# A change to a kernel

A Trainium2 kernel in raw Bass. Each change is traced through the code before it is run; then its result is given, and at the end why.

## The inputs

From the reference program:

~~~python
kernel_name = 'mk_gnn_resnorm_d4_gnn_r64_986ae4'
~~~

The reference program's inputs, by name, type and shape:

~~~text
x: float32 [100000, 64]
src: int32 [50000]
dst: int32 [50000]
edge_attr_8: float32 [50000, 8]
edge_type_8: int32 [50000]
edge_weight: float32 [50000]
L0_gnn_basis1: float32 [4, 64, 64]
L0_gnn_coeff1: float32 [8, 4]
L0_gnn_loop_w1: float32 [64, 64]
L0_gnn_bias1: float32 [64]
L0_gnn_basis2: float32 [4, 64, 64]
L0_gnn_coeff2: float32 [8, 4]
L0_gnn_loop_w2: float32 [64, 64]
L0_gnn_bias2: float32 [64]
L1_gnn_pp_W: float32 [64, 64]
L1_gnn_pp_b: float32 [64]
L1_gnn_pi_W1: float32 [128, 64]
L1_gnn_pi_b1: float32 [64]
L1_gnn_pi_W2: float32 [64, 512]
L1_gnn_ii_W: float32 [64, 64]
L1_gnn_ii_b: float32 [64]
L2_gnn_We0: float32 [64, 129]
L2_gnn_be0: float32 [64]
L2_gnn_Wn0: float32 [64, 128]
L2_gnn_bn0: float32 [64]
L2_gnn_We1: float32 [64, 129]
L2_gnn_be1: float32 [64]
L2_gnn_Wn1: float32 [64, 128]
L2_gnn_bn1: float32 [64]
L2_gnn_We2: float32 [64, 129]
L2_gnn_be2: float32 [64]
L2_gnn_Wn2: float32 [64, 128]
L2_gnn_bn2: float32 [64]
L3_gnn_W: float32 [8, 64, 64]
~~~

## The kernel

This version passes the check below. Parts that the changes do not touch are left out, as marked.

~~~python
from collections import namedtuple
from contextlib import ExitStack
import concourse.bass as bass
from concourse import mybir
F32 = mybir.dt.float32
BF16 = mybir.dt.bfloat16
I32 = mybir.dt.int32
ALU = mybir.AluOpType
ACT = mybir.ActivationFunctionType
AX = mybir.AxisListType
P = 128
D = 64
G = 4
W = G * P
K = 16
R = 8
NB = 4
SLOTS = 4
EPS = 1e-5
SLOPE = 0.01
SEED = 6
Group = namedtuple("Group", "n s i")
def build(nc, a, out):
    N = a["x"].shape[0]
    E = a["src"].shape[0]
    Q = -(-E // (2 * W)) * 2
    T = Q * G
# ... lines 28 to 30 left out
    CH = P * K
    FULL = N // CH
    TAILP = (N - FULL * CH) // K
    assert FULL * CH + TAILP * K == N
    CHUNKS = FULL + (TAILP > 0)
# ... lines 36 to 38 left out
    with ctx:
# ... lines 40 to 43 left out
        def dram(name, rows, cols=D):
            return nc.dram_tensor(name, [rows, cols], F32, kind="Internal").ap()
        base1 = dram("base1", N + W)
        base2 = dram("base2", N + W)
        base3 = dram("base3", N + W)
        mlp1 = dram("mlp1", N + W)
        mlp2 = dram("mlp2", N + W)
        mlp3 = dram("mlp3", N + W)
        base4 = dram("base4", N + W)
        p1 = dram("p1", N)
        x2 = dram("x2", N)
        x3 = dram("x3", N)
        rows_dst = dram("rows_dst", T, P)
        rows_src = dram("rows_src", T, P)
        ident = sb("ident", [P, P])
        epst = sb("epst", [P, 1])
        zero = sb("zero", [P, G, D])
        loop1 = sb("loop1", [P, P])
        loop2 = sb("loop2", [P, P])
        ppw = sb("ppw", [P, P])
        wna = [sb(f"wna{l}", [P, P]) for l in range(3)]
# ... lines 65 to 67 left out
        bas1 = sb("bas1", [P, NB, D])
        bas2 = sb("bas2", [P, NB, D])
# ... lines 70 to 75 left out
        bias = {n: sb("b_" + n, [P, D]) for n in names}
# ... lines 77 to 86 left out
        key = {"dst": sb("key_dst", [P, T]), "src": sb("key_src", [P, T])}
        ends = sb("ends", [P, Q, 2, G], I32)
        target = {"dst": sb("target_dst", [P, T], I32), "src": sb("target_src", [P, T], I32)}
        gap = {"dst": sb("gap_dst", [P, T]), "src": sb("gap_src", [P, T])}
# ... lines 91 to 93 left out
        coef1 = sb("coef1", [P, T, NB])
        coef2 = sb("coef2", [P, T, NB])
        coef3 = sb("coef3", [P, T, R])
        rows = [sb(f"rows{s}", [P, W]) for s in range(2)]
        rows2 = [sb(f"rows2{s}", [P, W]) for s in range(2)]
        ramp = sb("ramp", [P, W])
        gidx = [sb(f"gidx{s}", [P, 2, G], I32) for s in range(2)]
        sidx = [sb(f"sidx{s}", [P, G], I32) for s in range(2)]
        X = [sb(f"X{s}", [P, G, 2, D]) for s in range(2)]
        X1 = [x.rearrange("p k e d -> p (k e) d")[:, 0:G, :] for x in X]
# ... lines 104 to 106 left out
        XT = sb("XT", [P, W])
        hidT = sb("hidT", [D, W])
# ... lines 109 to 115 left out
        big = [sb(f"big{s}", [P, 2 * K * D]) for s in range(2)]
# ... lines 117 to 121 left out
        terms = big[0].rearrange("p (k c) -> p k c", k=G)
# ... lines 123 to 126 left out
        sq = [big[s][:, K * D:2 * K * D] for s in range(2)]
        o1 = [sb(f"o1_{s}", [P, K, D]) for s in range(2)] + [
            x.rearrange("p k w -> p (k w)").bitcast(F32).rearrange("p (k d) -> p k d", d=D) for x in same_b]
# ... lines 130 to 135 stand in the diff
        ps_hid = mm[0][:, 0:G * D]
        ps_hidT = mm[0][0:D, 0:W]
        ps_pair = mm[0][:, W:2 * W]
        ps_terms = spread.rearrange("p (k c) -> p k c", k=G)
# ... lines 140 to 163 stand in the diff
        ]
        def sem(name):
            return ctx.enter_context(nc.semaphore(name))
        class Count:
            def __init__(self, name, start):
                self.sem, self.at, self.total = sem(name), [], start
        counts = {}
        def counted(name, start=SEED):
            counts[name] = Count(name, start)
            return counts[name]
        loaded = [counted(f"loaded{s}", 0) for s in range(SLOTS)]
        stored = [counted(f"stored{s}", 0) for s in range(SLOTS)]
        rows2_in = [counted(f"rows2_in{s}", 0) for s in range(2)]
        rows_in = [counted(f"rows_in{s}", 0) for s in range(2)]
        gidx_in = [counted(f"gidx_in{s}", 0) for s in range(2)]
# ... lines 179 to 185 stand in the diff
                    "weighted", "reduced", "msg_biased", "msg_made", "high_made", "rest_made", "mid_made",
                    "parts_made", "msg_moved", "ranked", "flagged", "gap_taken", "target_made", "edge_term", "edge_biased", "hid_summed", "sumT_ready", "sumT_moved", "sum_ready", "sum_moved"]
        c = {n: counted(n) for n in per_item}
        pool_past = sem("pool_past")
# ... lines 190 to 192 left out
        for q in passes:
            for x in counts.values():
                x.at.append(x.total)
            if q["kind"] == "node":
# ... lines 197 to 200 left out
                used = {"none": [], "leaky": ["activated"],
# ... lines 202 to 206 left out
                used = used + (["completed"] if q["add"] else []) + (["doubled", "tanhed"] if q["tanh"] else [])
                for n in used:
                    c[n].total += CHUNKS
            else:
                ends_of = 1 if q["kind"] == "rel" else 2
# ... lines 212 to 218 left out
                used = ["compared", "x_used", "sum_ready", "sum_moved"] + (["activated"] if q["act"] else [])
# ... lines 220 to 222 left out
                if q["kind"] in ("pair", "mlp"):
                    used += ["hid_ready"]
                if q["kind"] == "pair":
                    used += ["hid_moved", "msg_biased", "msg_made"]
# ... lines 227 to 236 stand in the diff
        def item(name, i, n):
            return c[name].at[i] + n
# ... lines 239 to 241 left out
        cleared = sem("cleared")
# ... lines 243 to 281 left out
        def chunk_rows(t, at, parts):
            if isinstance(at, int):
                return t[at * CH:at * CH + parts * K, :].rearrange("(p k) d -> p k d", k=K)
            return t[bass.ds(at * CH, CH), :].rearrange("(p k) d -> p k d", k=K)
        def behind(g, lag, count=Q):
# ... lines 287 to 293 stand in the diff
                do(Group(n, n % 2, n // 2))
            with eng.Fori(0, loops) as i:
                for s in range(2):
                    do(Group(i * 2 + peel + s, s, i + peel // 2))
            for n in range(peel + 2 * loops, count + lag):
                do(Group(n, n % 2, n // 2))
        def pairs(eng, lag, do):
            steps(eng, lag, do, PAIRS, FULL // 2)
        def before(g, lag=0):
            g = behind(g, lag, PAIRS)
            if g is None:
                return []
            out = [(g.n * 2 + h, 2 * g.s + h, P, g.i) for h in range(2)]
# ... lines 307 to 312 stand in the diff
            for dst, src in setup_loads:
                sp.dma_start(dst, src).then_inc(setup_in, 16)
            n = 0
            for j, name in enumerate(("dst", "src")):
                sp.wait_ge(rows_made, j + 1)
                for k in range(TB):
                    m = min(P, T - k * P)
                    sp.dma_start((rows_dst, rows_src)[j][k * P:k * P + m, :], rowblk[0:m, k, :]).then_inc(rows_out, 16)
# ... lines 321 to 330 stand in the diff
                        for ch, s, parts, _ in before(g):
                            sp.wait_ge(c[last].sem, item(last, n, ch - SLOTS + 1))
                            sp.dma_start(in1[s][0:parts, :, :], chunk_rows(q["src"], ch, parts)
# ... lines 334 to 338 left out
                else:
                    table = rows_dst if q["by"] == "dst" else rows_src
                    tgt = target[q["by"]]
# ... lines 342 to 368 stand in the diff
            nc.gpsimd.memset(ident[:, :], 0.0).then_inc(made, 1)
            nc.gpsimd.memset(ramp[:, :], 1.0).then_inc(made, 1)
# ... lines 371 to 375 left out
            nc.gpsimd.affine_select(out=ramp, in_=ramp, compare_op=ALU.is_gt, fill=0.0, base=W - P,
                                    pattern=[[-1, W]], channel_multiplier=1).then_inc(made, 1)
            nc.gpsimd.iota(spare, pattern=[[0, Q], [P, G]], base=N, channel_multiplier=1).then_inc(made, 1)
            for t, x in spare_writes:
                pool.dma_start(t[N:N + W, :].rearrange("(p k) d -> p k d", k=G), zero[:, :, :]).then_inc(x.sem, 16)
            for n, q in enumerate(passes):
                if q["kind"] == "node":
# ... lines 383 to 386 left out
                    def store(g, q=q, n=n, ready=ready, buf=buf):
                        for ch, s, parts, _ in before(g):
                            for t, o in q["outs"]:
                                pool.wait_ge(c[ready[o]].sem, item(ready[o], n, ch + 1))
                                pool.sem_inc(pool_past, 1)
                                pool.dma_start(chunk_rows(t, ch, parts), buf[o][s][0:parts, :, :]
                                               ).then_inc(stored[s].sem, 16)
                    pairs(pool, 0, store)
# ... lines 395 to 412 stand in the diff
                        pool.wait_ge(sidx_in[g.s].sem, sidx_in[g.s].at[n] + 16 * (g.i + 1))
# ... lines 414 to 419 stand in the diff
                                in_=sums[g.s][:, k, :], in_offset=None, compute_op=ALU.add,
# ... lines 421 to 438 stand in the diff
        def bc_k(t, k):
            return t.unsqueeze(1).to_broadcast([P, k, D])
        @block.vector
        def _(dve):
            vec = nc.vector
            for name in by_dve:
                dve.sem_inc(c[name].sem, SEED)
# ... lines 446 to 455 left out
            dve.sem_inc(cleared, 1)
# ... lines 457 to 464 left out
            link(vec.tensor_scalar(pad, key["dst"], float(N), None, ALU.is_ge))
# ... lines 466 to 492 left out
            dve.sem_inc(turned, 1)
            dve.wait_ge(product, 4)
            link(vec.tensor_copy(fold.rearrange("p b d -> p (b d)"), mm[1][0:D, 0:R * D]))
            for j, name in enumerate(("dst", "src")):
# ... lines 497 to 502 left out
                dve.sem_inc(rows_made, 1)
            dve.sem_inc(setup_done, 1)
            for n, q in enumerate(passes):
                def after(name, cnt_, n=n):
                    dve.wait_ge(c[name].sem, item(name, n, cnt_))
                def sig(ins, name):
                    ins.then_inc(c[name].sem, 1)
                if q["kind"] == "node":
# ... lines 511 to 516 stand in the diff
                        group = before(g)
                        def arrived(s, i):
                            dve.wait_ge(loaded[s].sem, loaded[s].at[n] + 16 * n_in * (i + 1))
                        def free(s, i):
                            dve.wait_ge(stored[s].sem, stored[s].at[n] + 16 * len(q["outs"]) * i)
# ... lines 522 to 540 left out
                                sig(vec.tensor_reduce(stat[s][:, 0, :], in1[s][:, :, :], AX.X, ALU.add), "summed")
# ... lines 542 to 583 left out
                else:
# ... lines 585 to 589 left out
                    def compare(g, tok=tok, q=q, matrix=matrix):
                        dve.wait_ge(rows_in[g.s].sem, rows_in[g.s].at[n] + 16 * (g.i + 1))
                        after("sumT_ready" if q["kind"] == "mlp" else "sum_ready", g.n - 1)
                        for k in range(G):
                            last = vec.tensor_scalar(matrix[g.s][:, k, :], rows[g.s],
                                                     tok[:, bass.ds(g.n * G + k, 1)], None, ALU.is_equal)
                        sig(last, "compared")
                    def activate(g, q=q, ends_of=ends_of):
                        if q["act"]:
                            dve.wait_ge(gathered[g.s].sem, gathered[g.s].at[n] + 16 * G * ends_of * (g.i + 1))
                            x = X[g.s] if ends_of == 2 else X1[g.s]
                            sig(vec.scalar_tensor_tensor(out=x, in0=x, scalar=SLOPE, in1=x, op0=ALU.mult, op1=ALU.max),
                                "activated")
                    def rank(g, q=q):
                        name = q["rank"]
                        if name == "src":
                            dve.wait_ge(rows2_in[g.s].sem, rows2_in[g.s].at[n] + 16 * (g.i + 1))
                        row = rows[g.s] if name == "dst" else rows2[g.s]
                        for k in range(G):
                            m = (k + 1) * P
                            last = vec.scalar_tensor_tensor(
                                out=same[g.s][:, k, 0:m], in0=row[:, 0:m], scalar=key[name][:, bass.ds(g.n * G + k, 1)],
                                in1=ramp[:, W - m:W], op0=ALU.is_equal, op1=ALU.mult,
                                accum_out=cnt[g.s][:, 0, k:k + 1])
                        sig(last, "ranked")
                        at = bass.ds(g.n * G, G)
                        after("ranked", g.n + 1)
                        sig(vec.scalar_tensor_tensor(out=cnt[g.s][:, 0, :], in0=cnt[g.s][:, 0, :], scalar=0.5,
                                                     in1=pad[:, at], op0=ALU.is_gt, op1=ALU.max), "flagged")
                        after("flagged", g.n + 1)
                        sig(vec.tensor_tensor(cnt[g.s][:, 1, :], cnt[g.s][:, 0, :], gap[name][:, at], ALU.mult),
                            "gap_taken")
                        after("gap_taken", g.n + 1)
                        sig(vec.tensor_tensor(target[name][:, at], cnt[g.s][:, 1, :], key[name][:, at], ALU.add),
                            "target_made")
                    def weigh(g, q=q):
                        m = q["terms"]
                        after("reduced", g.n)
                        for h in range(2):
                            k = 2 * h
                            after("terms_ready", 2 * g.n + h + 1)
                            cf = q["coef"][:, bass.ds(g.n * G + k, 2), :].unsqueeze(3).to_broadcast([P, 2, m, D])
                            sig(vec.tensor_tensor(
                                terms[:, k:k + 2, 0:m * D].rearrange("p k (r d) -> p k r d", d=D),
                                ps_terms[:, k:k + 2, 0:m * D].rearrange("p k (r d) -> p k r d", d=D), cf, ALU.mult),
                                "weighted")
                        after("weighted", 2 * g.n + 2)
                        after("rest_made", g.n)
                        if q["kind"] == "pair":
                            after("msg_biased", g.n)
                        sig(vec.tensor_reduce(raw, terms[:, :, 0:m * D].rearrange("p k (r d) -> p k d r", d=D),
                                              AX.X, ALU.add), "reduced")
                        if q["kind"] == "pair":
                            after("reduced", g.n + 1)
                            after("msg_made", g.n)
                            sig(vec.tensor_tensor(hid, raw, bc_k(bias["L1_gnn_ii_b"], G), ALU.add), "msg_biased")
# ... lines 646 to 650 left out
                    def part_low(g):
                        after("mid_made", g.n + 1)
                        sig(vec.tensor_tensor(parts[g.s][:, :, 2, :], rest, parts[g.s][:, :, 1, :], ALU.subtract),
                            "parts_made")
                    def join_sums(g):
                        after("sum_ready", g.n + 1)
# ... lines 657 to 677 stand in the diff
                        if behind(g, 3):
                            join_sums(behind(g, 3))
                        if behind(g, 1):
                            compare(behind(g, 1))
                        if behind(g, 2):
                            part_low(behind(g, 2))
# ... lines 684 to 689 stand in the diff
                                              ALU.mult), "edge_term")
                        after("edge_term", g.n + 1)
                        sig(vec.tensor_tensor(hid, hid, bc_k(bias[f"L2_gnn_be{q['layer']}"], G), ALU.add),
                            "edge_biased")
# ... lines 694 to 697 left out
                            "hid_summed")
                        after("hid_summed", g.n + 1)
# ... lines 700 to 712 stand in the diff
                    act.wait_ge(c[name].sem, item(name, n, cnt_))
                def sig(ins, name):
                    ins.then_inc(c[name].sem, 1)
                if q["kind"] == "node":
                    def chunks(g, q=q, n=n):
# ... lines 718 to 727 left out
                        if q["tanh"]:
# ... lines 729 to 731 left out
                            for ch, s, _, i in before(g):
                                after("normed", ch + 1)
                                act.wait_ge(stored[s].sem, stored[s].at[n] + 32 * i)
# ... lines 735 to 741 left out
                else:
# ... lines 743 to 764 left out
                    def part_mid(g):
                        after("rest_made", g.n + 1)
                        sig(sc.copy(parts[g.s][:, :, 1, :], rest), "mid_made")
                    def move_sums(g):
                        after("sum_ready", g.n + 1)
                        act.wait_ge(scattered[g.s].sem, scattered[g.s].at[n] + 16 * G * g.i)
                        sig(sc.copy(sums[g.s].rearrange("p k d -> p (k d)"), ps_sum), "sum_moved")
# ... lines 772 to 781 stand in the diff
                        if behind(g, 0):
                            move_pair(g)
# ... lines 784 to 787 left out
                    def mlp(g):
                        if behind(g, 0):
                            move_pair(g)
                        old = behind(g, 1)
                        if old:
                            after("sumT_ready", old.n + 1)
# ... lines 794 to 801 stand in the diff
            for name in by_pe:
                pe.sem_inc(c[name].sem, SEED)
# ... lines 804 to 806 left out
            for l in range(3):
                last = te.matmul(tp[0][:, (3 + l) * D:(4 + l) * D], wet_in[:, l, :], ident[0:D, 0:D],
                                 start=True, stop=True)
            last.then_inc(product, 1)
# ... lines 811 to 813 left out
            for l in range(3):
                last = te.transpose(tp[1][:, (3 + l) * D:(4 + l) * D],
                                    wnb_in[l][:, :, :].rearrange("p h d -> p (h d)"), ident[0:D, 0:D])
            last.then_inc(product, 1)
            for b in range(R):
                last = te.transpose(mm[0][0:D, b * D:(b + 1) * D], piw2b[:, b, :], ident[0:D, 0:D])
            last.then_inc(product, 1)
# ... lines 821 to 823 left out
            last.then_inc(product, 1)
# ... lines 825 to 830 left out
            for n, q in enumerate(passes):
                def after(name, cnt_, n=n):
                    pe.wait_ge(c[name].sem, item(name, n, cnt_))
                def sig(ins, name):
                    ins.then_inc(c[name].sem, 1)
# ... lines 836 to 863 left out
                else:
                    ends_of = 1 if q["kind"] == "rel" else 2
                    def turn_pair(g, q=q, ends_of=ends_of):
                        if q["act"]:
                            after("activated", g.n + 1)
                        else:
                            pe.wait_ge(gathered[g.s].sem, gathered[g.s].at[n] + 16 * G * ends_of * (g.i + 1))
                        after("pair_moved", g.n)
                        x = X[g.s].rearrange("p k e d -> p (k e d)")
                        for k in range(G * ends_of // 2):
                            last = te.transpose(ps_pair[:, k * P:(k + 1) * P], x[:, k * P:(k + 1) * P], ident)
                        sig(last, "pair_transposed")
                        after("pair_transposed", g.n + 1)
                        pe.sem_inc(c["x_used"].sem, 1)
                    def hidden(g, q=q):
                        after("pair_moved", g.n + 1)
                        after("hid_summed", g.n)
                        for k in range(G):
                            last = te.matmul(ps_hid[:, k * D:(k + 1) * D], XT[:, k * P:(k + 1) * P], we[q["layer"]],
                                             start=True, stop=True)
                        sig(last, "hid_ready")
                    def hidden_turned(g):
                        after("pair_moved", g.n + 1)
                        after("hid_moved", g.n)
                        sig(te.matmul(ps_hidT, piw1, XT, start=True, stop=True), "hid_ready")
                    def make_terms(g, q=q):
                        after("pair_moved" if q["kind"] == "rel" else "hid_moved", g.n + 1)
                        mat = q["mat"].rearrange("p r d -> p (r d)")
                        for k in range(G):
                            if q["kind"] == "rel":
                                h = k % 2 * D
                                x, w = XT[h:h + D, k // 2 * P:(k // 2 + 1) * P], mat[h:h + D, :]
                            else:
                                x, w = hidT[:, k * P:(k + 1) * P], mat
                            if k % 2 == 0:
                                after("weighted", 2 * g.n - 1 + k // 2)
                            last = te.matmul(ps_terms[:, k, 0:q["terms"] * D], x, w, start=True, stop=True)
                            if k % 2:
                                sig(last, "terms_ready")
                    def add_up(g):
                        after("parts_made", g.n + 1)
                        after("compared", g.n + 1)
                        after("sum_moved", g.n)
                        for t in range(G):
                            for k in range(G):
                                last = te.matmul(ps_parts[:, t, :], same_b[g.s][:, k, t * P:(t + 1) * P],
# ... lines 910 to 912 left out
                    def add_up_turned(g):
# ... lines 914 to 916 left out
                        for k in range(G):
                            last = te.matmul(ps_sumT, msg[:, k, :], same[g.s][:, k, :],
# ... lines 919 to 933 left out
                    def pair(g):
# ... lines 935 to 942 left out
                    def mlp(g):
# ... lines 944 to 947 left out
                        if behind(g, 0):
# ... lines 949 to 956 stand in the diff
        "L1_gnn_pp_W", "L1_gnn_pp_b", "L1_gnn_pi_W1", "L1_gnn_pi_b1", "L1_gnn_pi_W2", "L1_gnn_ii_W", "L1_gnn_ii_b",
# ... lines 958 to 973 left out
~~~

## The check

Each version is built for the chip and then run in the instruction-level simulator with its race detector on. The run must end, and the outputs must be finite and agree with the reference within bounds. A version can fail by a data race, a semaphore race, a deadlock, NaN or inf, wrong values, a read of memory that it has not written, or a refusal by the build. The simulator fills memory that was never written with NaN and refuses most reads of bytes that still belong to an earlier tile. The race detector takes semaphore waits and drains, with what follows from them, as order. Queue order serves between TensorE's matmuls and transposes, except in the row-tile case below; on another engine it does not order a compute instruction's write after an earlier compute instruction's read, whatever the distance. It also counts as data races, when nothing orders them, two engines on one PSUM bank and 32-partition quadrant, reads included; two matmuls from different row tiles of one tiling mode into one bank and quadrant; and two Pool instructions in which different Q7 cores both read or both write the same 16 partitions, the cores being counted from each operand's start partition. A wait on an engine's compute instruction covers its earlier compute instructions. Most reads of SBUF or PSUM bytes last written under another tensor's name are refused, padding included.

## Change 1, to the kernel above

~~~diff
--- before.py
+++ after.py
@@ -130,6 +130,12 @@
         o2 = [same[s // 2][:, 2 * (s % 2):2 * (s % 2) + 2, :].rearrange("p a (b d) -> p (a b) d", d=D)
               for s in range(SLOTS)]
         stat = [sb(f"stat{s}", [P, 5, K]) for s in range(SLOTS)]
+        assert CHUNKS == Q // 2 and FULL == CHUNKS - 1
+        HK = K // 2
+        dense_x = [in1[s][:, 0:HK, :] for s in range(2)]
+        dense_xT = [big[1][:, s * W:(s + 1) * W] for s in range(2)]
+        dense_out = o1[0]
+        nothing = in2[0]
         spread = ps("spread", [P, 4 * W])
         tp = [spread[:, 2 * W * s:2 * W * (s + 1)] for s in range(2)]
         mm = [ps(f"mm{s}", [P, 2 * W]) for s in range(2)]
@@ -140,24 +146,29 @@
         ps_parts = mm[1].rearrange("p (k c) -> p k c", k=G)[:, :, 0:3 * D]
         ps_sumT = tp[1][0:D, 0:W]
         ps_sum = mm[1][:, W:W + G * D]
+        ps_dense_T = {"rel": mm[0][:, 0:W], "mlp": mm[1][:, 0:W]}
+        ps_dense = ps_terms[:, 0:2, W // 2:W]
         def node(src, prep, outs, mat=None, shift=None, src2=None, add=False, tanh=False):
             return dict(kind="node", src=src, src2=src2, prep=prep, mat=mat, shift=shift, add=add, tanh=tanh, outs=outs)
         def edge(kind, table, to, by="dst", **more):
-            more.setdefault("rank", None)
-            return dict(kind=kind, table=table, to=to, by=by, behind={"mlp": 2, "rel": 4, "pair": 4}[kind], **more)
+            for name in ("rank", "dense", "fill"):
+                more.setdefault(name, None)
+            return dict(kind=kind, table=table, to=to, by=by, rows={"mlp": 0, "rel": 1, "pair": 0}[kind],
+                        behind={"mlp": 2, "rel": 4, "pair": 4}[kind], **more)
+        def dense(src, mat, shift, leaky):
+            return dict(src=src, mat=mat, shift=shift, leaky=leaky)
         passes = [
-            node(a["x"], "none", [(base1, "o1")], loop1, "L0_gnn_bias1"),
-            edge("rel", a["x"], base1, coef=coef1, mat=bas1, terms=NB, act=False, rank="dst"),
-            node(base1, "leaky", [(base2, "o1")], loop2, "L0_gnn_bias2", src2=a["x"], add=True),
-            edge("rel", base1, base2, coef=coef2, mat=bas2, terms=NB, act=True, rank="src"),
+            edge("rel", a["x"], base1, coef=coef1, mat=bas1, terms=NB, act=False, rank="dst",
+                 dense=dense(a["x"], loop1, "L0_gnn_bias1", False), fill=(base2, a["x"])),
+            edge("rel", base1, base2, coef=coef2, mat=bas2, terms=NB, act=True, rank="src",
+                 dense=dense(base1, loop2, "L0_gnn_bias2", True)),
             node(base2, "norm", [(base3, "o1"), (p1, "o2")], ppw, "L1_gnn_pp_b", tanh=True),
             edge("pair", p1, base3, by="src", coef=attr, mat=fold, terms=R, act=False),
             node(base3, "norm", [(mlp1, "o1"), (x2, "o2")], wna[0], "L2_gnn_bn0"),
-            edge("mlp", x2, mlp1, layer=0, act=False),
-            node(mlp1, "leaky", [(mlp2, "o1")], wna[1], "L2_gnn_bn1"),
-            edge("mlp", mlp1, mlp2, layer=1, act=True),
-            node(mlp2, "leaky", [(mlp3, "o1")], wna[2], "L2_gnn_bn2"),
-            edge("mlp", mlp2, mlp3, layer=2, act=True),
+            edge("mlp", x2, mlp1, layer=0, act=False, fill=(mlp2, None)),
+            edge("mlp", mlp1, mlp2, layer=1, act=True,
+                 dense=dense(mlp1, wna[1], "L2_gnn_bn1", True), fill=(mlp3, None)),
+            edge("mlp", mlp2, mlp3, layer=2, act=True, dense=dense(mlp2, wna[2], "L2_gnn_bn2", True)),
             node(mlp3, "leaky add norm", [(x3, "o1"), (base4, "o1")], src2=x2),
             edge("rel", x3, base4, coef=coef3, mat=w3, terms=R, act=False),
             node(base4, "norm", [(out, "o1")]),
@@ -179,7 +190,10 @@
         sidx_in = [counted(f"sidx_in{s}", 0) for s in range(2)]
         gathered = [counted(f"gathered{s}", 0) for s in range(2)]
         scattered = [counted(f"scattered{s}", 0) for s in range(2)]
-        per_item = ["activated", "added", "summed", "averaged", "centered", "squared", "sq_summed",
+        dense_in = [counted(f"dense_in{s}", 0) for s in range(2)]
+        dense_added = counted("dense_added", 0)
+        filled = counted("filled", 32)
+        per_item = ["dense_turned", "dense_moved", "dense_made", "dense_done", "dense_activated", "activated", "added", "summed", "averaged", "centered", "squared", "sq_summed",
                     "rooted", "inverted", "normed", "doubled", "transposed", "moved", "multiplied", "biased",
                     "completed", "tanhed",
                     "compared", "x_used", "pair_transposed", "pair_moved", "hid_ready", "hid_moved", "terms_ready",
@@ -227,10 +241,17 @@
                 if q["kind"] == "mlp":
                     used += ["edge_term", "edge_biased", "hid_summed", "msg_moved", "sumT_ready", "sumT_moved"]
                 used += ["ranked", "flagged", "gap_taken", "target_made"] if q["rank"] else []
+                if q["dense"]:
+                    used += ["dense_turned", "dense_moved", "dense_made", "dense_done"]
+                    used += ["dense_activated"] if q["dense"]["leaky"] else []
+                    dense_added.total += 16 * CHUNKS
+                    for s in range(2):
+                        dense_in[s].total += 16 * CHUNKS
+                filled.total += 16 * CHUNKS * (q["fill"] is not None)
                 for n in used:
                     c[n].total += Q * (2 if n in ("terms_ready", "weighted") else 1)
         spare_writes = list(zip([base1, base2, base3, mlp1, mlp2, mlp3, base4],
-                                [stored[0], stored[1], stored[2], stored[3], scattered[0], scattered[1], scattered[1]]))
+                                [stored[0], stored[1], stored[2], stored[3], scattered[0], scattered[1], dense_added]))
         for _, x in spare_writes:
             x.total += 16
             x.at = [n + 16 for n in x.at]
@@ -287,7 +308,7 @@
             s = (g.s - lag) % 2
             at = Group(g.n - lag, s, g.i + (g.s - lag - s) // 2)
             return None if isinstance(at.n, int) and not 0 <= at.n < count else at
-        def steps(eng, lag, do, count=Q, alike=Q):
+        def steps(eng, lag, do, count=Q, alike=2 * FULL):
             peel = lag + lag % 2
             loops = (alike - peel) // 2
             for n in range(peel):
@@ -307,6 +328,8 @@
             if isinstance(g.n, int):
                 out = [(ch, s, P if ch < FULL else TAILP, i) for ch, s, _, i in out if ch < CHUNKS]
             return out
+        def part_of(h):
+            return TAILP if isinstance(h.i, int) and h.i == FULL else P
         @block.sync
         def _(sp):
             sp.wait_ge(cleared, 1)
@@ -321,10 +344,11 @@
                     n += 16
                 sp.wait_ge(rows_out, n)
             for n, q in enumerate(passes):
+                if n:
+                    for s in range(2):
+                        sp.wait_ge(scattered[s].sem, scattered[s].at[n])
+                    sp.wait_ge(dense_added.sem, dense_added.at[n])
                 if q["kind"] == "node":
-                    if n:
-                        for s in range(2):
-                            sp.wait_ge(scattered[s].sem, scattered[s].at[n])
                     last = {"none": "transposed", "leaky": "activated"}.get(q["prep"], "normed")
                     last = "completed" if q["add"] else last
                     def load(g, q=q, n=n, last=last):
@@ -342,27 +366,34 @@
                     if q["by"] == "src":
                         sp.wait_ge(c["target_made"].sem, c["target_made"].at[n])
                     def load(g, q=q, n=n, table=table, tgt=tgt):
-                        now = behind(g, 0)
+                        now, at, old = behind(g, 0), behind(g, q["rows"]), behind(g, q["behind"])
                         if now:
                             sp.wait_ge(c["x_used"].sem, item("x_used", n, now.n - 1))
                             sp.dma_start(gidx[now.s], ends[:, bass.ds(now.n, 1), :, :].rearrange("p a e t -> p (a e) t")
                                          ).then_inc(gidx_in[now.s].sem, 16)
-                            sp.wait_ge(c["compared"].sem, item("compared", n, now.n - 1))
-                            if q["rank"]:
-                                sp.wait_ge(c["ranked"].sem, item("ranked", n, now.n - 1))
-                            sp.dma_start(rows[now.s], table[bass.ds(now.n * G, G), :]
-                                         .rearrange("t p -> (t p)").partition_broadcast(P)).then_inc(rows_in[now.s].sem, 16)
-                            if q["rank"] == "src":
-                                sp.dma_start(rows2[now.s], rows_src[bass.ds(now.n * G, G), :]
-                                             .rearrange("t p -> (t p)").partition_broadcast(P)
-                                             ).then_inc(rows2_in[now.s].sem, 16)
-                        old = behind(g, q["behind"])
                         if old:
                             if q["rank"] == "dst":
                                 sp.wait_ge(c["target_made"].sem, item("target_made", n, old.n + 1))
                                 sp.sem_inc(sp_past, 1)
                             sp.wait_ge(scattered[old.s].sem, scattered[old.s].at[n] + 16 * G * old.i)
                             sp.dma_start(sidx[old.s], tgt[:, bass.ds(old.n * G, G)]).then_inc(sidx_in[old.s].sem, 16)
+                        if at:
+                            sp.wait_ge(c["compared"].sem, item("compared", n, at.n - 1))
+                            if q["rank"]:
+                                sp.wait_ge(c["ranked"].sem, item("ranked", n, at.n - 1))
+                            sp.dma_start(rows[at.s], table[bass.ds(at.n * G, G), :]
+                                         .rearrange("t p -> (t p)").partition_broadcast(P)).then_inc(rows_in[at.s].sem, 16)
+                            if q["rank"] == "src":
+                                sp.dma_start(rows2[at.s], rows_src[bass.ds(at.n * G, G), :]
+                                             .rearrange("t p -> (t p)").partition_broadcast(P)
+                                             ).then_inc(rows2_in[at.s].sem, 16)
+                        half = behind(g, 1)
+                        if q["dense"] and half:
+                            sp.wait_ge(c["dense_turned"].sem, item("dense_turned", n, half.n - 1))
+                            m = part_of(half)
+                            sp.dma_start(dense_x[half.s][0:m, :, :],
+                                         chunk_rows(q["dense"]["src"], half.i, m)[:, half.s * HK:(half.s + 1) * HK, :]
+                                         ).then_inc(dense_in[half.s].sem, 16)
                     steps(sp, q["behind"], load)
         @block.gpsimd
         def _(pool):
@@ -395,18 +426,35 @@
                 else:
                     for s in range(SLOTS):
                         pool.wait_ge(stored[s].sem, stored[s].at[n])
+                    if n:
+                        for s in range(2):
+                            pool.wait_ge(scattered[s].sem, scattered[s].at[n])
+                        pool.wait_ge(dense_added.sem, dense_added.at[n])
+                    if q["dense"]:
+                        pool.wait_ge(filled.sem, filled.at[n])
                     ends_of = 1 if q["kind"] == "rel" else 2
-                    def gather(g, q=q, n=n, ends_of=ends_of):
-                        pool.wait_ge(c["x_used"].sem, item("x_used", n, g.n - 1))
+                    def gather(g, part, q=q, n=n, ends_of=ends_of):
+                        if part == 0:
+                            pool.wait_ge(c["x_used"].sem, item("x_used", n, g.n - 1))
+                            pool.sem_inc(pool_past, 1)
+                            pool.wait_ge(gidx_in[g.s].sem, gidx_in[g.s].at[n] + 16 * (g.i + 1))
+                            pool.sem_inc(pool_past, 1)
+                        for j in range(G * ends_of // 2):
+                            k, e = divmod(part * G * ends_of // 2 + j, ends_of)
+                            pool.indirect_dma_start(
+                                out=X[g.s][:, k, e, :] if ends_of == 2 else X1[g.s][:, k, :], out_offset=None,
+                                in_=q["table"][0:N, :],
+                                in_offset=bass.IndirectOffsetOnAxis(ap=gidx[g.s][:, e, k:k + 1], axis=0),
+                            ).then_inc(gathered[g.s].sem, 16)
+                    def add_dense(g, q=q, n=n):
+                        pool.wait_ge(c["dense_done"].sem, item("dense_done", n, 2 * g.i + 2))
                         pool.sem_inc(pool_past, 1)
-                        pool.wait_ge(gidx_in[g.s].sem, gidx_in[g.s].at[n] + 16 * (g.i + 1))
+                        last = behind(g, q["behind"] - 3) or Group(Q - 1, 1, Q // 2 - 1)
+                        pool.wait_ge(scattered[last.s].sem, scattered[last.s].at[n] + 16 * G * (last.i + 1))
                         pool.sem_inc(pool_past, 1)
-                        for e in range(ends_of):
-                            for k in range(G):
-                                pool.indirect_dma_start(
-                                    out=X[g.s][:, k, e, :] if ends_of == 2 else X1[g.s][:, k, :], out_offset=None, in_=q["table"][0:N, :],
-                                    in_offset=bass.IndirectOffsetOnAxis(ap=gidx[g.s][:, e, k:k + 1], axis=0),
-                                ).then_inc(gathered[g.s].sem, 16)
+                        m = part_of(g)
+                        pool.dma_start(chunk_rows(q["to"], g.i, m), dense_out[0:m, :, :], accum_op=ALU.add
+                                       ).then_inc(dense_added.sem, 16)
                     def scatter(g, q=q, n=n):
                         pool.wait_ge(c["sum_moved"].sem, item("sum_moved", n, g.n + 1))
                         pool.sem_inc(pool_past, 1)
@@ -414,6 +462,10 @@
                         pool.sem_inc(pool_past, 1)
                         pool.wait_ge(scattered[1 - g.s].sem, scattered[1 - g.s].at[n] + 16 * G * (g.i + g.s))
                         pool.sem_inc(pool_past, 1)
+                        if q["dense"]:
+                            chunks = g.i + g.s - (4 - q["behind"]) // 2
+                            pool.wait_ge(dense_added.sem, dense_added.at[n] + 16 * chunks)
+                            pool.sem_inc(pool_past, 1)
                         for k in range(G):
                             pool.indirect_dma_start(
                                 out=q["to"], out_offset=bass.IndirectOffsetOnAxis(ap=sidx[g.s][:, k:k + 1], axis=0),
@@ -421,18 +473,22 @@
                             ).then_inc(scattered[g.s].sem, 16)
                     def fetch_and_add(g, q=q):
                         if behind(g, 0):
-                            gather(g)
+                            gather(g, 0)
+                        if q["dense"] and g.s and behind(g, 4):
+                            add_dense(behind(g, 4))
+                        if behind(g, 0):
+                            gather(g, 1)
                         if behind(g, q["behind"]):
                             scatter(behind(g, q["behind"]))
-                    steps(pool, q["behind"], fetch_and_add)
+                    steps(pool, 4 if q["dense"] else q["behind"], fetch_and_add)
             for s in range(SLOTS):
                 pool.wait_ge(stored[s].sem, stored[s].total)
-        by_dve = ["activated", "added", "summed", "averaged", "centered", "sq_summed", "inverted", "normed",
+        by_dve = ["dense_done", "dense_activated", "activated", "added", "summed", "averaged", "centered", "sq_summed", "inverted", "normed",
                   "biased", "completed", "compared", "weighted", "reduced", "msg_biased", "rest_made", "parts_made",
                   "msg_moved", "edge_term", "edge_biased", "hid_summed", "ranked", "flagged", "gap_taken", "target_made"]
-        by_act = ["squared", "rooted", "doubled", "moved", "tanhed", "pair_moved", "hid_moved", "msg_made",
+        by_act = ["dense_moved", "squared", "rooted", "doubled", "moved", "tanhed", "pair_moved", "hid_moved", "msg_made",
                   "high_made", "mid_made", "sumT_moved", "sum_moved"]
-        by_pe = ["transposed", "multiplied", "pair_transposed", "hid_ready", "terms_ready", "sumT_ready",
+        by_pe = ["dense_turned", "dense_made", "transposed", "multiplied", "pair_transposed", "hid_ready", "terms_ready", "sumT_ready",
                  "sum_ready", "x_used"]
         def bc_d(t):
             return t.unsqueeze(2).to_broadcast([P, t.shape[1], D])
@@ -511,6 +567,7 @@
                     if n:
                         for s in range(2):
                             dve.wait_ge(scattered[s].sem, scattered[s].at[n])
+                        dve.wait_ge(dense_added.sem, dense_added.at[n])
                     prep = q["prep"]
                     n_in = 1 + (q["src2"] is not None)
                     def chunks(g, q=q, n=n, prep=prep, n_in=n_in):
@@ -657,21 +714,39 @@
                         dve.wait_ge(scattered[g.s].sem, scattered[g.s].at[n] + 16 * G * g.i)
                         sig(vec.tensor_reduce(sums[g.s], ps_parts.rearrange("p k (c d) -> p k d c", d=D), AX.X,
                                               ALU.add), "sum_moved")
+                    def dense_leaky(h):
+                        dve.wait_ge(dense_in[h.s].sem, dense_in[h.s].at[n] + 16 * (h.i + 1))
+                        x = dense_x[h.s]
+                        sig(vec.scalar_tensor_tensor(out=x, in0=x, scalar=SLOPE, in1=x, op0=ALU.mult, op1=ALU.max),
+                            "dense_activated")
+                    def dense_finish(h, q=q):
+                        after("dense_made", h.n + 1)
+                        dve.wait_ge(dense_added.sem, dense_added.at[n] + 16 * h.i)
+                        sig(vec.tensor_tensor(dense_out[:, h.s * HK:(h.s + 1) * HK, :].rearrange("p (a b) d -> p a b d", a=2),
+                                              ps_dense.rearrange("p a (b d) -> p a b d", d=D),
+                                              bias[q["dense"]["shift"]].unsqueeze(1).unsqueeze(1)
+                                              .to_broadcast([P, 2, HK // 2, D]), ALU.add), "dense_done")
+                    def both(g, q=q):
+                        do[kind](g)
+                        if q["dense"]:
+                            if q["dense"]["leaky"] and behind(g, 1):
+                                dense_leaky(behind(g, 1))
+                            if behind(g, 3):
+                                dense_finish(behind(g, 3))
                     def rel(g, q=q):
                         if behind(g, 2):
                             part_rest(behind(g, 2))
+                        if behind(g, 0):
+                            activate(g)
+                        if behind(g, 2):
+                            compare(behind(g, 2))
+                            part_low(behind(g, 2))
+                            if q["rank"]:
+                                rank(behind(g, 2))
+                        if behind(g, 1):
+                            weigh(behind(g, 1))
                         if behind(g, 3):
                             join_sums(behind(g, 3))
-                        if behind(g, 0):
-                            activate(g)
-                        if behind(g, 1):
-                            compare(behind(g, 1))
-                        if behind(g, 2):
-                            part_low(behind(g, 2))
-                        if behind(g, 1):
-                            if q["rank"]:
-                                rank(behind(g, 1))
-                            weigh(behind(g, 1))
                     def pair(g):
                         if behind(g, 2):
                             part_rest(behind(g, 2))
@@ -684,6 +759,8 @@
                         if behind(g, 1):
                             weigh(behind(g, 1))
                     def mlp(g, q=q):
+                        if not behind(g, 0):
+                            return
                         compare(g)
                         after("msg_moved", g.n)
                         sig(vec.tensor_tensor(hid, bc_k(wet[q["layer"]], G), bc_d(weight[:, bass.ds(g.n * G, G)]),
@@ -700,13 +777,18 @@
                         after("sumT_ready", g.n)
                         sig(vec.scalar_tensor_tensor(out=msg, in0=hid, scalar=SLOPE, in1=hid, op0=ALU.mult,
                                                      op1=ALU.max), "msg_moved")
-                    kind = q["kind"]
-                    steps(dve, {"rel": 3, "pair": 3, "mlp": 0}[kind], {"rel": rel, "pair": pair, "mlp": mlp}[kind])
+                    kind, do = q["kind"], {"rel": rel, "pair": pair, "mlp": mlp}
+                    steps(dve, 3 if q["dense"] or kind != "mlp" else 0, both)
         @block.scalar
         def _(act):
             sc = nc.scalar
             for name in by_act:
                 act.sem_inc(c[name].sem, SEED)
+            act.wait_ge(cleared, 1)
+            act.dma_start(base1[0:FULL * CH, :].rearrange("(c p k) d -> p c (k d)", p=P, k=K),
+                          nothing.rearrange("p k d -> p (k d)").unsqueeze(1).to_broadcast([P, FULL, K * D])
+                          ).then_inc(filled.sem, 16)
+            act.dma_start(chunk_rows(base1, FULL, TAILP), nothing[0:TAILP, :, :]).then_inc(filled.sem, 16)
             act.wait_ge(setup_done, 1)
             for n, q in enumerate(passes):
                 def after(name, cnt_, n=n):
@@ -772,10 +854,9 @@
                     def rel(g):
                         if behind(g, 2):
                             part_high(behind(g, 2))
+                            part_mid(behind(g, 2))
                         if behind(g, 0):
                             move_pair(g)
-                        if behind(g, 2):
-                            part_mid(behind(g, 2))
                     def pair(g):
                         if behind(g, 2):
                             part_high(behind(g, 2))
@@ -794,8 +875,21 @@
                             after("sum_ready", old.n)
                             sig(sc.copy(sumT, ps_sumT), "sumT_moved")
                             move_sums(old)
-                    kind = q["kind"]
-                    steps(act, 1 if kind == "mlp" else 2, {"rel": rel, "pair": pair, "mlp": mlp}[kind])
+                    def dense_move(h):
+                        after("dense_turned", h.n + 1)
+                        after("dense_made", h.n - 1)
+                        sig(sc.copy(dense_xT[h.s], ps_dense_T[kind]), "dense_moved")
+                    def both(g, q=q):
+                        do[kind](g)
+                        if q["dense"] and behind(g, 2):
+                            dense_move(behind(g, 2))
+                        if q["fill"] and g.s == 0 and behind(g, 0):
+                            to, rows_of = q["fill"]
+                            m = part_of(g)
+                            act.dma_start(chunk_rows(to, g.i, m), nothing[0:m, :, :] if rows_of is None else
+                                          chunk_rows(rows_of, g.i, m)).then_inc(filled.sem, 16)
+                    kind, do = q["kind"], {"rel": rel, "pair": pair, "mlp": mlp}
+                    steps(act, 1 if kind == "mlp" and not q["dense"] else 2, both)
         @block.tensor
         def _(pe):
             te = nc.tensor
@@ -949,8 +1043,33 @@
                             hidden(g)
                         if behind(g, 1):
                             project(behind(g, 1))
-                    kind = q["kind"]
-                    steps(pe, {"rel": 3, "pair": 3, "mlp": 1}[kind], {"rel": rel, "pair": pair, "mlp": mlp}[kind])
+                    def dense_multiply(h, q=q):
+                        after("dense_moved", h.n + 1)
+                        after("dense_done", h.n)
+                        for k in range(HK // 2):
+                            last = te.matmul(ps_dense[:, k // 2, k % 2 * P:(k % 2 + 1) * P],
+                                             dense_xT[h.s][:, k * P:(k + 1) * P], q["dense"]["mat"],
+                                             start=True, stop=True)
+                        sig(last, "dense_made")
+                    def dense_turn(h, q=q):
+                        if q["dense"]["leaky"]:
+                            after("dense_activated", h.n + 1)
+                        else:
+                            pe.wait_ge(dense_in[h.s].sem, dense_in[h.s].at[n] + 16 * (h.i + 1))
+                        after("dense_moved", h.n)
+                        for k in range(HK // 2):
+                            last = te.transpose(ps_dense_T[kind][:, k * P:(k + 1) * P],
+                                                dense_x[h.s][:, 2 * k:2 * k + 2, :].rearrange("p k d -> p (k d)"), ident)
+                        sig(last, "dense_turned")
+                    def both(g, q=q):
+                        if q["dense"]:
+                            if behind(g, 3):
+                                dense_multiply(behind(g, 3))
+                            if behind(g, 2):
+                                dense_turn(behind(g, 2))
+                        do[kind](g)
+                    kind, do = q["kind"], {"rel": rel, "pair": pair, "mlp": mlp}
+                    steps(pe, 3 if q["dense"] or kind != "mlp" else 1, both)
 _INS = ["x", "src", "dst", "edge_attr_8", "edge_type_8", "edge_weight",
         "L0_gnn_basis1", "L0_gnn_coeff1", "L0_gnn_loop_w1", "L0_gnn_bias1",
         "L0_gnn_basis2", "L0_gnn_coeff2", "L0_gnn_loop_w2", "L0_gnn_bias2",
~~~

### Trace

1. The hunks, in order.
- New views: `dense_x` (half of `in1[s]`), `dense_xT` (columns 0 to 1023 of `big[1]`), `dense_out = o1[0]`, `nothing = in2[0]`; an assert on `CHUNKS`, `Q`, `FULL`.
- New PSUM views: `ps_dense_T` (`mm[0][:, 0:W]` for rel, `mm[1][:, 0:W]` for mlp) and `ps_dense = ps_terms[:, 0:2, W // 2:W]`. Four node passes are folded into edge passes through `dense` and `fill`.
- New counters: `dense_in`, `dense_added`, `filled` (start 32), five `dense_*` items; the spare write of `base4` moves to `dense_added`.
- `steps` loops to `2 * FULL`; `part_of` is new.
- Sync: pass-start waits, `rows` loads lagged by 1 for rel, the `dense_x` load.
- Pool: split gather, `add_dense` (accumulating DMA into `q["to"]`), a `dense_added` wait in `scatter`.
- Vector: `dense_leaky`, `dense_finish`, rel reordered.
- Scalar: zero fill of `base1`, `dense_move`, per-chunk fills.
- Tensor: `dense_multiply`, `dense_turn`.

2. PSUM banks. A bank holds 512 fp32, as the Trainium skill, "PSUM — Partial Sum Buffer", states. `spread` is 4 banks, one per `k` of `ps_terms`. `mm[0]` has `ps_hid` in its first bank and `ps_pair` in its second. In rel, `ps_parts` covers both banks of `mm[1]`, and `mm[0][:, 0:W]` is free for `ps_dense_T`. In mlp, `ps_sumT` is spread bank 2, `ps_sum` is the second bank of `mm[1]`, and its first bank is free. `ps_dense` lies in spread banks 0 and 1, columns 256 to 511. In the dense rel passes `make_terms` writes columns 0 to 255 (`NB * D`) of those same banks. The same page states that different addresses in one bank and quadrant still collide, so these banks need a full trace.

3. Accesses to banks 0 and 1 in a dense rel pass. `dense_multiply(h)` runs first in Tensor step h+3. `dense_finish(h)` runs last in Vector step h+3. `weigh(m)` runs in Vector step m+1. The Tensor `rel` body is left out, so the step of `make_terms(m)` is not printed.
- Does `make_terms` write while `dense_finish` reads? For m = 4, k = 0, the wait is `weighted` ≥ 2·4−1 = 7. The seventh `weighted` is the first half of `weigh(3)`, Vector step 4. That covers `dense_finish(0)` (step 3) and not `dense_finish(1)`, which ends step 4.
- `dense_finish(1)` waits `dense_made` ≥ 2, from `dense_multiply(1)` at the start of Tensor step 4. `dense_multiply(2)` at the start of Tensor step 5 waits `dense_done` ≥ 2, which is `dense_finish(1)`.
- If `make_terms(4)` runs in Tensor step 5 (lag 1), it follows that sequencer wait and is ordered after `dense_finish(1)`. If it ran in step 4 (lag 0), it would race.
- Lag 0 would mean Tensor waits on `pair_moved` right after its own `turn_pair`. The printed lines do not decide the lag, so both cases stay in view.

4. Under lag 1, does `dense_multiply` write while `weigh` reads? Tensor step 5 runs `dense_multiply(2)`, then `make_terms(4)`. The last reader of banks 0 and 1 before it is `weigh(3)`, Vector step 4, which precedes `dense_finish(1)`. The wait `after("dense_done", h.n)` with h.n = 2 covers it. `weigh(4)` waits `terms_ready` ≥ 9, issued after `dense_multiply(2)` on Tensor. `dense_finish(2)` reads before `dense_multiply(3)` and `make_terms(5)`, held by `dense_done` ≥ 3. The first dense trip is Tensor step 3: `dense_multiply(0)` waits `dense_done` ≥ 0, which the seed meets at once. `weigh(1)` (Vector step 2) read banks 0 and 1 after `make_terms(1)` in Tensor step 2.

5. Is `weigh(1)` ordered before `dense_multiply(0)`? The other wait is `dense_moved` ≥ 1, from Scalar step 2. `dense_move(0)` follows `part_high(0)`, `part_mid(0)` and `move_pair(2)`, and waits `dense_turned` ≥ 1 (start of Tensor step 2).
- `part_mid(0)` waits `rest_made` ≥ 1, which is `part_rest(0)` at the start of Vector step 2. In the new order `weigh(1)` comes later in that step.
- `move_pair(2)` depends on `turn_pair(2)`. In pass 1 that waits `activated` ≥ 3, and `activate(2)` also precedes `weigh(1)`. In pass 0 it waits on `gathered` in place of `activated`.
- `make_terms(1)` waits `weighted` ≥ 1 and ≥ 2, both from `weigh(0)`.
- `add_up(0)` needs `parts_made` ≥ 1 and feeds `join_sums(0)` in Vector step 3. With `behind` 4 and Tensor lag 3 it runs after `dense_multiply(0)` or, at lag 2, waits only on `part_low(0)` and `compare(0)`, which precede `weigh(1)`.

No printed wait links `weigh(1)` to `dense_multiply(0)`. For h ≥ 1 the link is `dense_finish(h−1)`; for h = 0 that instruction does not exist in the pass, and the count comes from the seed or the previous pass. A Vector read and a Tensor write of banks 0 and 1 are then unordered in the peeled steps of pass 0. Under lag 0 step 3 found a race on the same banks, so either lag leaves an unordered pair.

6. `ps_dense_T` and `dense_xT`. `dense_turn(h)` waits `dense_moved` ≥ h, the previous copy out. `dense_move(h)` waits `dense_made` ≥ h−1, the last reader of slot `h.s`. `terms` is in `big[0]`, apart from `big[1]`. These orders hold. The `dense_x` load waits `dense_turned` ≥ half.n−1, the last reader of that slot.

7. `nothing = in2[0]`. The Scalar queue reads it after `cleared` ≥ 1. The memsets before `dve.sem_inc(cleared, 1)` are left out. On the tail chunk only `TAILP` partitions of `dense_x` are loaded, and the rest hold earlier chunks. The fill for `mlp2` and `mlp3` reads `in2[0]` before the only remaining `src2` pass, so zeros would persist.

8. Accumulating DMAs. For rel, `add_dense` at Pool step 5 (h = 1) waits for the scatter of group 0, issued in step 4; `scatter(1)` then waits `dense_added` ≥ 16·(0+1). For mlp at step 5, `last` is group 2, issued in step 4; `scatter(3)` waits 16·(1+1−1) = 16. A negative count at group 0 rests on a base of at least 16, given by the earlier dense rel passes. The final `add_dense` at step Q+3 for rel has `last` = Q−2; `scatter(Q−1)` follows and waits for it. `dense_finish(2)` waits `dense_added` ≥ 16 before rewriting `dense_out`. These are serial.

9. Fills. `filled.at[0]` = 32 matches the two initial DMAs, and each dense pass waits for the total of earlier fills. The spare write to `base1` touches rows from N on, outside the fill. The spare write of `mlp3` on `scattered[1]` is now alone there, which fits `at`.

10. Weighing. The counts balance and no deadlock shows. The gap of step 5 comes in Tensor step 3 of the first pass, and the detector counts two engines on one bank and quadrant. It could be closed only by a wait in the unprinted Tensor `rel` body. An unwritten `in2[0]` would be met earlier but depends on unseen lines. The forecast is a PSUM data race between `dense_multiply(0)` and `weigh(1)`.

Verdict before the run: it fails with a data race (chance of passing: 22 in 100).

### Result

The version failed with a data race.

~~~text
PsumBankConflict: PSUM bank conflict (core 0): DVE READ(spread) and the earlier PE WRITE(spread) both use PSUM bank 0, partitions 0-31, and nothing orders them: the earlier instruction is PE instruction #60 and engine DVE is only synchronized with PE instructions through #56.
Prior Instruction I-8830 :  PE Matmult out=[dt.float32@spread_set+384:[[2048, 128], [1, 128]]] in=[dt.float32@loop1_set:[[128, 128], [1, 128]], dt.float32@big1_set+128:[[2048, 128], [1, 128]]] start_tensor_calc=True stop_tensor_calc=True tile_size=(128, 128) tile_position=(0, 0) 
Current Instruction I-4709 : DVE TensorTensor wait:S[terms_ready]>=11 out=[dt.float32@big0_set:[[2048, 128], [512, 2], [1, 256]]] in=[dt.float32@spread_set:[[2048, 128], [512, 2], [1, 256]], dt.float32@coef1_set+32:[[1568, 128], [1, 8], [0, 64]]] op=AluOpType.mult  update:S[weighted]++1
~~~

## Trying a fix

Step 5 named `weigh(1)`; the message shows `weigh(2)`: DVE waits `terms_ready`>=11, which is 6 + 2·2 + 1, and reads `coef1_set+32`. PE #60 writes `spread_set+384` from `big1_set+128`: k = 1 of `dense_multiply(0)`. DVE knows PE through #56, so #56 to #58 are `make_terms(2)`, k = 1 to 3, and #59 is the dense k = 0. Hence `make_terms(g)` has lag 0. At Tensor step g, the added `dense_multiply(g-3)` writes banks 0 and 1 before any wait for `weigh(g-1)`. The same slip lets `make_terms(g)`, which waits only for 2g-1 `weighted`, write while `dense_finish(g-3)` reads. Both orders need waits. Moving `dense_finish` ahead of `join_sums` keeps the second wait independent of `add_up(g-3)`, whose place among left-out lines is unknown.

~~~diff
--- before.py
+++ after.py
@@ -732,5 +732,5 @@
                             if q["dense"]["leaky"] and behind(g, 1):
                                 dense_leaky(behind(g, 1))
-                            if behind(g, 3):
+                            if kind == "mlp" and behind(g, 3):
                                 dense_finish(behind(g, 3))
                     def rel(g, q=q):
@@ -747,4 +747,6 @@
                             weigh(behind(g, 1))
                         if behind(g, 3):
+                            if q["dense"]:
+                                dense_finish(behind(g, 3))
                             join_sums(behind(g, 3))
                     def pair(g):
@@ -983,4 +985,6 @@
                     def make_terms(g, q=q):
                         after("pair_moved" if q["kind"] == "rel" else "hid_moved", g.n + 1)
+                        if q["dense"] and behind(g, 3):
+                            after("dense_done", behind(g, 3).n + 1)
                         mat = q["mat"].rearrange("p r d -> p (r d)")
                         for k in range(G):
@@ -1064,4 +1068,6 @@
                     def both(g, q=q):
                         if q["dense"]:
+                            if kind == "rel" and behind(g, 1):
+                                after("weighted", 2 * behind(g, 1).n + 1)
                             if behind(g, 3):
                                 dense_multiply(behind(g, 3))
~~~

The `weighted` wait puts the first half of `weigh(g-1)` before `dense_multiply(g-3)`, and the `dense_done` wait puts `dense_finish(g-3)` before `make_terms(g)`. Both counts come from Vector step g, which up to there needs Tensor steps before g and the dense product itself. `behind` drops the wait past group Q-1, so no count is exceeded. Left-out bodies could still close a cycle, and a later fault in the mlp passes may have been hidden. Chance of passing: 77 in 100.

The patched version passed the check.

The run confirms that the added waits satisfy the check and close no cycle; the patched version was not run on a chip. The patch cures the fault. It gives up the overlap of `dense_turn` and `turn_pair` with the first half of `weigh(g-1)`, and of `make_terms(g)` with `dense_finish(g-3)`. At Tensor steps 1 and 2 the `weighted` wait has no dense product to protect. The `dense_done` wait and the moved `dense_finish` were not tested alone.

## Why change 1 failed

The Trainium skill, "PSUM — Partial Sum Buffer", gives the rule: two engines on one bank and quadrant collide even at disjoint columns. On a chip an overlap raises `PSUM_COLLISION`, status 1004, and the reader mostly gets wrong data.

Before the change `make_terms` alone wrote these banks in a rel pass, ordered by `terms_ready` and `weighted`. The waits of `dense_multiply(h)` reach at most Vector step h+2, one step short of `weigh(h+2)`.

The trace in hindsight. The trace named the right banks but the wrong pair. Step 2 decided it by finding the shared banks.

Steps 4 and 5 rested on the left-out Tensor `rel` body and assumed lag 1; the message implies lag 0. Step 5, "No printed wait links `weigh(1)` to `dense_multiply(0)`", is then false: `make_terms(2)` waits `weighted` ≥ 3, the half of `weigh(1)` that reads banks 0 and 1, before `dense_multiply(0)`. Step 4's "`weigh(4)` waits `terms_ready` ≥ 9, issued after `dense_multiply(2)`" does not hold at lag 0: `make_terms(4)` runs in Tensor step 4, before `dense_multiply(2)`. Its "The last reader of banks 0 and 1 before it is `weigh(3)`" fails at lag 0 as well: that reader is `weigh(4)`, in Vector step 5, and no wait covers it. So step 4 cleared the kind of pair that the message reports. Other sentences of step 4 fail at lag 0 too: `make_terms(1)` runs in Tensor step 1, not step 2, and `dense_done` ≥ 3 does not hold back `make_terms(5)`, which runs in Tensor step 5, before `dense_multiply(3)` waits for that count.

Step 10 repeats the pair of step 5, and its "It could be closed only by a wait in the unprinted Tensor `rel` body" is false: the pair that is really open, `weigh(2)` and `dense_multiply(0)`, is closed by a wait in the printed Tensor `both`.

Step 3's second fault, `make_terms(4)` against `dense_finish(1)` at lag 0, stands by the code, though no run showed it; the patched version orders the pair by the `dense_done` wait. Step 7's doubt on `in2[0]` is settled for the simulator: the patched version keeps those lines and passed.

To carry over. When a change places a new matmul output in the unused columns of a PSUM bank that another stage already uses, check every access by another engine to the same 32-partition quadrants of that bank against the new write, at each possible pipeline lag. Disjoint columns give no protection; a semaphore order, a separate bank or separate quadrants do.
